# A change to a kernel

A Trainium2 kernel in raw Bass. Each change is traced through the code before it is run; then its result is given, and at the end why.

## The inputs

The reference program's inputs, by name, type and shape:

~~~text
L0_attn_u: float32 [8, 512, 512]
L0_attn_in_proj_w: float32 [2368, 512]
L0_attn_conv_w: float32 [1280, 4]
L0_attn_conv_b: float32 [1280]
L0_attn_dt_bias: float32 [64]
L0_attn_A_log: float32 [64]
L0_attn_D: float32 [64]
L0_attn_norm_weight: float32 [1024]
L0_attn_out_proj_w: float32 [512, 1024]
L0_ffn_gate_up_packed: int32 [2816, 64]
L0_ffn_gate_up_scales: float16 [4, 2816]
L0_ffn_down_packed: int32 [512, 176]
L0_ffn_down_scales: float16 [11, 512]
~~~

## The kernel

This version passes the check below. Parts that the changes do not touch are left out, as marked.

~~~python
from contextlib import ExitStack
import numpy as np
import concourse.bass as bass
from concourse import mybir
ALU = mybir.AluOpType
ACT = mybir.ActivationFunctionType
AX = mybir.AxisListType
F32 = mybir.dt.float32
F16 = mybir.dt.float16
BF16 = mybir.dt.bfloat16
I32 = mybir.dt.int32
U16 = mybir.dt.uint16
RMAX = bass.bass_isa.ReduceOp.max
P = 128
NB = 8
L = 512
DM = 512
KT = DM // P
DI = 1024
CT = DI // P
NH = 64
HD = DI // NH
NS = 128
NP = NH // 2
CH = 64
NC = L // CH
NG = 4
LH = L // 2
SLOTS = NC * NG
TT = L // P
TAPS = 4
IN_COLS = NH + 2 * NS + 2 * DI
# ... lines 33 to 38 stand in the diff
W_BLOCKS = [(0, NH + 2 * NS)] + [(NH + 2 * NS + i * 4 * P, 4 * P) for i in range(2 * DI // (4 * P))]
W_NEEDED = {"dt": 1, "x0": 2, "x4": 3, "z0": 4, "z4": 5}
DT_STEPS = 25
# ... lines 42 to 56 left out
IN_COL = {"dt": 0, "B": NH, "C": NH + NS}
IN_COL |= {f"x{i}": NH + 2 * NS + i * P for i in range(CT)}
IN_COL |= {f"z{i}": NH + 2 * NS + DI + i * P for i in range(CT)}
def need(eng, sem, value):
    if isinstance(value, int) and value <= 0:
        return
    eng.wait_ge(sem, value)
def banks_of(uses):
    return [i % 2 for i in range(len(uses))]
class Stage:
    def __init__(self, kind, b):
        self.kind = kind
        self.scan = b if kind != "pro" else None
        self.proj = {"pro": 0, "body": b + 1, "last": None}[kind]
        uses = {"pro": PRO_USES, "body": BODY_USES, "last": LAST_USES}
        uses = {k: u + [(SLOTS, name) for name in TAIL[k] if name[0] not in "ae" and name != "q3"] for k, u in uses.items()}
        self.uses, self.tail = uses[kind], TAIL[kind]
        pro, body = [[banks_of(uses[k]).count(i) for i in range(2)] for k in ("pro", "body")]
        self.base = [0, 0] if kind == "pro" else [b * body[i] + pro[i] for i in range(2)]
    def bank(self, name):
        at = [u for _, u in self.uses].index(name)
# ... lines 78 to 83 left out
        return Stage("pro", 0) if isinstance(self.scan, int) and self.scan == 0 else Stage("body", self.scan - 1)
    def last_z(self):
# ... lines 86 to 91 stand in the diff
    def step(self, ins, then=None):
        self.k += 1
        ins.then_inc(self.sem, 1)
        self.eng.wait_ge(self.sem, self.base + self.k)
        if then:
            then(self.eng)
    def end(self):
        assert self.k == self.per, (self.k, self.per)
def build(nc, u_t, u_tok, w_in_t, conv_w, conv_b, dt_bias, a_log, d_skip, norm_w, w_out_t,
          gu_words, gu_scales, dn_words, dn_scales, all_scales, c_sel, c_rhs, c_lhs, c_dec, c_ident, c_mask,
          c_shift, out, nb=NB):
    ctx = ExitStack()
    with ctx:
        def sem(name):
            return ctx.enter_context(nc.semaphore(name))
        cs_dram = nc.dram_tensor("cs_dram", [nb, 3 * NH, L], BF16, kind="Internal")
# ... lines 108 to 123 left out
        up_factor, dn_in_scale, down_undo = scal[:, 2:3], scal[:, 3:4], scal[:, 6:7]
# ... lines 125 to 191 left out
        fw_hi = sb("fw_hi", [P, 2, DEC], F16)
        fw_lo = sb("fw_lo", [P, 2, DEC], F16)
        p1.close()
        rooms = [(xs, k * XB_COLS) for k in range(KT - 1)] + [(pre, (CT - 1) * L)]
        w_xb, w_z = [[t[:, :, :].rearrange("p a b -> p (a b)")[:, at:at + n] for t, at in places]
                     for n, places in ((XB_COLS, rooms), (DI, [(zg, k * DI) for k in range(KT)]))]
        assert (KT - 1) * XB_COLS <= CT * L and XB_COLS <= 3 * L
        def w_src(k, col, n):
            return w_xb[k][:, col:col + n] if col < XB_COLS else w_z[k][:, col - XB_COLS:col - XB_COLS + n]
        p2 = ExitStack()
        def sb2(name, shape, dt=F32):
            return p2.enter_context(nc.sbuf_tensor(name, shape, dt))
        gu_w = sb2("gu_w", [P, KT, 2 * FI], F16)
# ... lines 205 to 220 stand in the diff
        junk = sb2("junk", [P, DM])
        ss2 = sb2("ss2", [P, 2])
        ms2 = sb2("ms2", [P, 2])
        ri2 = sb2("ri2", [P, 2])
        rk2 = sb2("rk2", [P, 2])
# ... lines 226 to 232 stand in the diff
        ps_d = [bank("ps_d0"), bank("ps_d1")]
        ps_t, ps_s, ps_yd, ps_yo = bank("ps_t"), bank("ps_s"), bank("ps_yd"), bank("ps_yo")
# ... lines 235 to 252 left out
        x1_out = [sem("x1_out0"), sem("x1_out1")]
# ... lines 254 to 300 left out
        xh_done = sem("xh_done")
        xl_done = sem("xl_done")
        gs_in = sem("gs_in")
        gs_done = sem("gs_done")
        gu_full = sem("gu_full")
        act_read = sem("act_read")
        dve_read = sem("dve_read")
        part_done = sem("part_done")
        sg_done = sem("sg_done")
        hf_done = sem("hf_done")
        hh_done = sem("hh_done")
        hl_done = sem("hl_done")
        dn_full = sem("dn_full")
        ss_done = sem("ss_done")
        ms_done = sem("ms_done")
        ri_done = sem("ri_done")
        o_chain = sem("o_chain")
        rs_done = sem("rs_done")
        o_done = sem("o_done")
        out_out = [sem("out_out0"), sem("out_out1")]
        W_STEPS = KT + 2
        N_GW = 16 * (W_STEPS + 3)
# ... lines 323 to 329 stand in the diff
        SLICE_G, SLICE_D = 2 * FI // NB, DM // NB
        assert SLICE_G == DEC and FT * SLICE_D == 2 * DEC
        fw_units = [("g", i) for i in range(KT)] + [("d", i) for i in range(2)]
        DECODE_AT = {"body": {21: [(0, 0), (0, 1)], 25: [(0, 2), (0, 3)], 27: [(1, 0), (1, 1)], 29: [(1, 2), (1, 3)]},
# ... lines 334 to 340 stand in the diff
        @block.sync
        def _(sp):
            def load_u(b, wait):
                if wait:
                    need(sp, u_hi_done, b * KT)
                    settled(sp)
                    need(sp, u_lo_done, b * KT)
                    settled(sp)
                    need(sp, u_max, b)
                    settled(sp)
                sp.dma_start(u32[:, :, :], u_t.rearrange("(k p) t -> p k t", p=P)[:, :, bass.ds(b * L, L)])\
                  .then_inc(u_in, 16)
            def store_parts(b):
                sp.wait_ge(dt_dve, (b + 1) * DT_STEPS)
                settled(sp)
# ... lines 356 to 403 left out
            def load_res(b, tt):
                need(sp, x1_out[tt % 2], b * 32 + 16 * (tt // 2))
                settled(sp)
                sp.dma_start(res[:, tt % 2, :], u_tok[bass.ds(b * L + tt * P, P), :]).then_inc(res_in[tt % 2], 16)
            def store_x1(b, tt):
                sp.wait_ge(x1_done, b * TT + tt + 1)
                settled(sp)
                sp.dma_start(x1_dram[bass.ds(b * L + tt * P, P), :], res[:, tt % 2, :]).then_inc(x1_out[tt % 2], 16)
            def load_fw(b, k):
# ... lines 413 to 422 left out
                for dst, src in loads:
                    sp.dma_start(dst, src).then_inc(fw_in[k % 2], 16)
            def store_fw(b, k):
# ... lines 426 to 428 left out
                if kind == "g":
                    sp.dma_start(gu_dram[i][:, bass.ds(b * SLICE_G, DEC)], fw_hi[:, k % 2, :]).then_inc(fw_out[k % 2], 16)
# ... lines 431 to 451 left out
            def load_weights(step):
                if step < KT:
                    cols = slice(0, SLICE_G * (nb - 1))
                    sp.dma_start(gu_w[:, step, cols], gu_dram[step][:, cols]).then_inc(gw_in, 16)
                else:
                    part, cols = step - KT, slice(0, SLICE_D * (nb - 1))
                    sp.dma_start((dn_hi, dn_lo)[part][:, :, cols], dn_dram[part][:, :, cols]).then_inc(gw_in, 16)
            def load_last_slices():
                cols = slice(SLICE_G * (nb - 1), SLICE_G * nb)
                sp.dma_start(gu_w[:, :, cols], gu_dram.rearrange("k p n -> p k n")[:, :, cols]).then_inc(gw_in, 16)
                cols = slice(SLICE_D * (nb - 1), SLICE_D * nb)
                for part in range(2):
                    sp.dma_start((dn_hi, dn_lo)[part][:, :, cols], dn_dram[part][:, :, cols]).then_inc(gw_in, 16)
            def load_xa(f):
                need(sp, tr_full, f * KT)
                settled(sp)
                sp.dma_start(xa[:, :, :], x1_dram[bass.ds(f * L, L), :].rearrange("(t p) n -> p t n", p=P)).then_inc(xa_in, 16)
            def ahead(st, n):
# ... lines 470 to 476 left out
                if n == 2 + W_STEPS:
                    for k in range(2):
                        sp.wait_ge(x1_out[k], 32)
# ... lines 480 to 528 left out
            for dst, src in small:
                sp.dma_start(dst, src).then_inc(small_in, 16)
            for k in range(KT):
                sp.dma_start(w_z[k], w_in_t[k * P:(k + 1) * P, XB_COLS:IN_COLS]).then_inc(w_z_in[k], 16)
            for dst, src in later:
                if src.dtype == U16:
                    src = src.bitcast(BF16)
                sp.dma_start(dst, src).then_inc(const_in, 16)
# ... lines 537 to 542 left out
            with sp.Fori(1, nb - 1) as i:
                body(Stage("body", i))
            body(Stage("last", nb - 1))
            for k in range(2):
                sp.wait_ge(x1_out[k], nb * 32)
            def load_xr(f, tt):
# ... lines 549 to 569 stand in the diff
        def _(pe):
            mm, tr = nc.tensor.matmul, nc.tensor.transpose
            def project(st, name):
# ... lines 573 to 580 left out
                col, m = IN_COL[name], (NH if name == "dt" else P)
                passes = [(w_hi, u_hi), (w_hi, u_lo), (w_lo, u_hi)]
                for k in range(KT):
                    for j, (w, u) in enumerate(passes):
# ... lines 585 to 587 left out
            def square_sum(st, tt):
                pe.wait_ge(sum_chain, (st.scan * NC + 2 * tt + 2) * 3)
                if tt == TT - 1:
                    pe.wait_ge(y1_done, (st.scan + 1) * 7)
                    mm(ps_yo[:, 0:1], ssum[:, tt * P:(tt + 1) * P], ones[:, :], start=True, stop=True).then_inc(q3_full, 1)
# ... lines 593 to 664 left out
            def turn(f, tiles):
                pe.wait_ge(xa_in, 16 * (f + 1))
                for i in tiles:
                    need(pe, xl_done, f * KT + i - 1)
                    for t in range(TT):
                        last = tr(ps_t2[i % 2][:, t * P:(t + 1) * P], xa[:, t, i * P:(i + 1) * P], ident[:, :])
                    last.then_inc(tr_full, 1)
# ... lines 672 to 688 left out
            def tail(st):
                if st.kind == "last":
                    pe.wait_ge(e_done, nb * SLOTS)
                    turn(0, range(KT))
                for name in st.tail:
                    if name[0] == "a":
                        aux(st.proj, 0, int(name[1]))
                    elif name[0] == "e":
# ... lines 697 to 703 left out
            pe.wait_ge(w_out_done, 1)
            body(Stage("body", 0))
# ... lines 706 to 749 stand in the diff
            for name in ("o2", "o3"):
                bk, _, full = end.bank(name)
                pe.wait_ge(in_free[bk], full)
# ... lines 753 to 762 stand in the diff
            def split_hi(b, before, tiles):
                act.wait_ge(u_scale, (b + 1) * 5)
# ... lines 765 to 767 left out
                for k in tiles:
                    ac(u_hi[:, k, :], u32[:, k, :], ACT.Identity, scale=uscale[:, 0:1]).then_inc(u_hi_done, 1)
            def take_dt(st):
# ... lines 771 to 773 left out
                for h in range(2):
                    last = ac(dta[h * NH:(h + 1) * NH, :], ps_in[bk][0:NH, h * LH:(h + 1) * LH], ACT.Identity,
                              bias=dtbias[:, 0:1], scale=uundo[0:NH, 0:1])
                last.then_inc(in_free[bk], 1)
            def exp_dt(b):
                act.wait_ge(dt_dve, b * DT_STEPS + 1)
                ac(dtb[:, :], dtb[:, :], ACT.Exp).then_inc(dt_act, 1)
            def exp_cs(b):
                act.wait_ge(dt_dve, b * DT_STEPS + 17)
                need(act, e_out, b * E_OUT)
                ac(ecs[:, :], dte[:, :], ACT.Exp).then_inc(ecs_done, 1)
                ac(ends[:, :], dte[:, CH - 1:LH:CH], ACT.Exp).then_inc(ends_done, 1)
            def ln_dt(b):
                act.wait_ge(dt_dve, b * DT_STEPS + 15)
                ac(dtc[:, :], dta[:, :], ACT.Ln).then_inc(dt_act, 1)
# ... lines 789 to 795 left out
            def silu_all(st):
# ... lines 797 to 802 left out
                ac(bc[:, :, :], pre[:, 0:2, :], ACT.Silu).then_inc(silu_done, 1)
                for h in range(2):
                    ac(xs[:, 4 * h:4 * h + 4, :], pre[:, 2 + 4 * h:6 + 4 * h, :], ACT.Silu).then_inc(silu_done, 1)
            def take_z(st, name):
# ... lines 807 to 814 left out
                ac(zg[:, int(name[1]), :], ps_in[bk][:, :], ACT.Silu, scale=uundo[:, 0:1]).then_inc(in_free[bk], 1)
# ... lines 816 to 838 left out
            def square(b, c):
                act.wait_ge(gate_done, b * NC + c + 1)
                need(act, sum_chain, (b * NC + c) * 3)
                ac(sq[:, :, :], zg[:, :, c * CH:(c + 1) * CH], ACT.Square).then_inc(sq_done, 1)
            def exp_group(b, n):
# ... lines 844 to 846 left out
                ac(decay[:, n % NG, :, :].rearrange("p a b -> p (a b)"), ps_d[n % 2][:, :], ACT.Exp).then_inc(e_done, 1)
            def body(st):
                b = st.scan
                for n in range(SLOTS):
# ... lines 851 to 861 left out
                        exp_dt(st.proj)
                    if st.proj is not None and n == 20:
# ... lines 864 to 879 stand in the diff
                    order.remove("z3")
                    order.insert(order.index("z4"), "z3")
                for name in order:
# ... lines 883 to 887 left out
                    elif name[0] == "a":
                        aux(st.proj, 0, int(name[1]))
                    elif name[0] == "e":
                        exp_group(st.proj, int(name[1]))
                    elif name[0] == "z":
                        take_z(st, name)
            def weights_hi(block):
                col, n = W_BLOCKS[block]
                for k in range(KT):
                    ac(w_hi[:, k, col:col + n], w_src(k, col, n), ACT.Identity, scale=w_in_scale).then_inc(w_hi_done, 1)
            act.wait_ge(small_in, N_SMALL)
            ac(aneg[:, :], aneg[:, :], ACT.Exp).then_inc(pro_act, 1)
# ... lines 900 to 921 left out
            tail(pro)
            body(Stage("body", 0))
# ... lines 924 to 977 stand in the diff
            def measure_u(b):
                dve.wait_ge(u_in, (b + 1) * 16)
                need(dve, u_all, b)
                v.tensor_reduce(umax[:, :], u32[:, :, :], AX.XY, ALU.max, apply_absolute_value=True).then_inc(u_max, 1)
            def scale_u(b, before):
                ch = Chain(dve, u_scale, 5, b)
# ... lines 984 to 995 left out
            def split_lo(b, tiles):
                for k in tiles:
                    dve.wait_ge(u_hi_done, b * KT + k + 1)
                    v.scalar_tensor_tensor(u_lo[:, k, :], u32[:, k, :], uscale[:, 0:1], u_hi[:, k, :],
                                           ALU.mult, ALU.subtract).then_inc(u_lo_done, 1)
# ... lines 1001 to 1056 left out
            def decode(b, k, part):
# ... lines 1058 to 1075 left out
                elif kind == "d":
                    need(dve, fw_out[k % 2], b * FW_DMA + 16 * (k // 2))
                    ch.step(v.tensor_copy(fw_hi[:, k % 2, :], fw_w[:, :]))
                    v.tensor_tensor(fw_lo[:, k % 2, :], fw_w[:, :], fw_hi[:, k % 2, :], ALU.subtract).then_inc(fw_done, 1)
# ... lines 1080 to 1087 left out
            def add_state(b, c, h2):
                def part(ap):
# ... lines 1090 to 1092 left out
                if c == 0:
                    need(dve, yo_full, b * 7)
                    v.tensor_copy(part(state[:, :]), new).then_inc(s_add, 1)
                else:
                    dve.wait_ge(sd_done, b * 6 + c)
                    dve.wait_ge(yo_full, b * 7 + c)
                    v.tensor_tensor(part(state[:, :]), new, part(state_d[:, :]), ALU.add).then_inc(s_add, 1)
            def flat(ap):
                return ap.rearrange("p a b -> p (a b)")
            def y_before(b, c):
                if c > 0:
# ... lines 1104 to 1110 left out
                    v.tensor_tensor(y[:, c % 2, :, :], y[:, c % 2, :, :], yoff[:, :, :], ALU.add).then_inc(y2_done, 1)
            def y_all(b, c):
# ... lines 1113 to 1115 left out
                v.tensor_tensor(flat(y[:, c % 2, :, :]), ps_yd[:, :], flat(y[:, c % 2, :, :]), ALU.add).then_inc(y_done, 1)
            def mean_square(st, tt):
# ... lines 1118 to 1124 left out
                v.tensor_scalar(msv[:, tt:tt + 1], src[:, 0:1], 1.0 / DI, 1e-5, ALU.mult, ALU.add).then_inc(free, 1)
            def norm_tile(st, tt):
# ... lines 1127 to 1134 left out
                v.scalar_tensor_tensor(res[:, i, :], ps_in[bk][:, :], rinv[:, tt:tt + 1], res[:, i, :],
                                       ALU.mult, ALU.add).then_inc(in_free[bk], 1)
                dve.wait_ge(in_free[bk], full)
                ch.step(v.bn_stats(bn[:, i, :], res[:, i, :]), settled)
                ch.step(v.bn_aggr(mv[:, i, :], bn[:, i, :]))
                v.tensor_scalar(mv[:, i, 1:2], mv[:, i, 1:2], 1e-5, None, ALU.add).then_inc(ln_chain, 1)
            def norm_tile_end(st, tt):
                b, i = st.scan, tt % 2
                dve.wait_ge(rstd_done, b * TT + tt + 1)
                v.tensor_scalar(res[:, i, :], res[:, i, :], mv[:, i, 0:1], rstd[:, i:i + 1],
                                ALU.subtract, ALU.mult).then_inc(x1_done, 1)
            def use_in(st, slot):
                for name in st.at(slot):
                    if name in CONV_TILES:
                        taps(st, name)
                    elif name[0] == "q":
                        mean_square(st, int(name[1]))
                    elif name[0] == "o":
# ... lines 1153 to 1162 stand in the diff
                mixing(b, 0)
                mixing(b, 1)
                for n in range(SLOTS):
# ... lines 1166 to 1191 left out
                    for k, part in DECODE_AT[st.kind].get(n, []):
                        decode(b, k, part)
                y_all(b, NC - 1)
                norm_tile_end(st, TT - 2)
# ... lines 1196 to 1202 stand in the diff
                                    ALU.mult, ALU.mult).then_inc(gs_done, 1)
                use_in(st, SLOTS)
# ... lines 1205 to 1207 left out
                for k in DECODE_LATE[st.kind]:
                    for part in range(4):
                        decode(b, k, part)
            ch = Chain(dve, pro_dve, W_SCALED, 0)
# ... lines 1212 to 1240 left out
            def weights_lo(block):
                col, n = W_BLOCKS[block]
                for k in range(KT):
                    dve.wait_ge(w_hi_done, KT * block + k + 1)
                    v.scalar_tensor_tensor(w_lo[:, k, col:col + n], w_src(k, col, n), w_in_scale,
                                           w_hi[:, k, col:col + n], ALU.mult, ALU.subtract).then_inc(w_lo_done, 1)
# ... lines 1247 to 1270 left out
            last.then_inc(w_out_done, 1)
            body(Stage("body", 0))
# ... lines 1273 to 1308 stand in the diff
                v.tensor_scalar(ms2[:, i:i + 1], ss2[:, i:i + 1], 1.0 / DM, 1e-6, ALU.mult, ALU.add).then_inc(ms_done, 1)
            def residual(f, tt):
                i = tt % 2
                ch = Chain(dve, o_chain, 20, f)
                ch.k = 5 * tt
                dve.wait_ge(ri_done, f * TT + tt + 1)
                ch.step(v.tensor_scalar(rk2[:, i:i + 1], ri2[:, i:i + 1], down_undo, None, ALU.mult))
# ... lines 1316 to 1321 stand in the diff
            def normed(f, tt):
                i = tt % 2
# ... lines 1324 to 1347 stand in the diff
            def reduce_u(b):
                pool.wait_ge(u_max, b + 1)
                need(pool, u_scale, b * 5)
                settled(pool)
                g_.partition_all_reduce(umax_all[:, :], umax[:, :], P, RMAX).then_inc(u_all, 1)
            def to_end(b, n):
# ... lines 1354 to 1358 left out
                pairs = slice(g * CT, (g + 1) * CT)
                g_.tensor_tensor(xend[:, pairs, :], xpad[:, c % 2, pairs, :],
# ... lines 1361 to 1373 left out
            def gate(st, c):
# ... lines 1375 to 1379 left out
                g_.tensor_tensor(zg[:, :, t], y[:, c % 2, :, :], zg[:, :, t], ALU.mult).then_inc(gate_done, 1)
# ... lines 1381 to 1388 left out
            def root(st, tt):
# ... lines 1390 to 1394 left out
                g_.tensor_tensor(rinv[:, tt:tt + 1], msv[:, tt:tt + 1], half[:, :], ALU.pow).then_inc(rinv_done, 1)
            def ln_root(b, tt):
                pool.wait_ge(ln_chain, b * 12 + 3 * tt + 3)
                g_.tensor_tensor(rstd[:, tt % 2:tt % 2 + 1], mv[:, tt % 2, 1:2], half[:, :], ALU.pow).then_inc(rstd_done, 1)
            def body(st):
# ... lines 1400 to 1420 left out
                gate(st, NC - 1)
# ... lines 1422 to 1426 left out
            g_.memset(xpad[:, :, :, :], 0.0).then_inc(pro_pool, 1)
            reduce_u(0)
            pool.wait_ge(pro_dve, MAXES_READY)
            g_.partition_all_reduce(maxes_all[:, :], maxes[:, :], P, RMAX).then_inc(pro_pool, 1)
            reduce_u(1)
            body(Stage("body", 0))
# ... lines 1433 to 1454 stand in the diff
                g_.tensor_tensor(ri2[:, i:i + 1], ms2[:, i:i + 1], half[:, :], ALU.pow).then_inc(ri_done, 1)
            def root_of_var(f, tt):
# ... lines 1457 to 1473 stand in the diff
    import concourse.bacc as bacc
    from concourse.bass_utils import run_bass_kernel_spmd
# ... lines 1476 to 1481 left out
    args.append(nc.dram_tensor("out", [NB * L, DM], F32, kind="ExternalOutput").ap())
    build(nc, *args)
    result = run_bass_kernel_spmd(nc, [arrays], core_ids=[0])
    return result.results[0]["out"].reshape(NB, L, DM)
def lay_out(u, w_in, conv_w, conv_b, dt_bias, a_log, d, norm_w, w_out, gu, gu_s, dn, dn_s):
# ... lines 1487 to 1491 left out
    zs, xb, ds = w_in[:DI], w_in[DI:2 * DI + 2 * NS], w_in[2 * DI + 2 * NS:]
# ... lines 1493 to 1536 left out
~~~

## The check

Each version is built for the chip and then run in the instruction-level simulator with its race detector on. The run must end, and the outputs must be finite and agree with the reference within bounds. A version can fail by a data race, a semaphore race, a deadlock, NaN or inf, wrong values, a read of memory that it has not written, or a refusal by the build. The simulator fills memory that was never written with NaN and refuses most reads of bytes that still belong to an earlier tile.

## Change 1, to the kernel above

~~~diff
--- before.py
+++ after.py
@@ -33,6 +33,10 @@
 FI = 1408
 FT = FI // P
 GU_SCALES = KT * 2 * FI // P
+GU_ORDER = [("g", 0), ("g", 2), ("u", 0), ("u", 2), ("g", 1), ("g", 3), ("u", 1), ("u", 3)]
+UE = len(GU_ORDER)
+UNITS = FT * UE
+TILE_UNITS = UNITS // TT
 ALL_SCALES = GU_SCALES + FT * DM // P
 MAXES_READY, W_SCALED = 2, 6
 XB_COLS = NH + 2 * NS + DI
@@ -86,6 +90,34 @@
         found = [self.bank(f"z{i}") for i in (CT - 2, CT - 1)]
         assert found[0][0] != found[1][0]
         return [(bk, full) for bk, _, full in found]
+class Period:
+    def __init__(self, f, par, at):
+        self.f, self.d, self.par = f, f - 1, par
+        self.gate, self.down, self.older, self.next = at < NB, 1 <= at <= NB, at >= 2, at + 1 < NB
+        self.first = at == 0
+    def tiles(self, u, lag):
+        at = u - lag
+        if self.older and at == 0:
+            return [(self.d - 1, TT - 1)]
+        if self.down and at > 0 and at % TILE_UNITS == 0:
+            return [(self.d, at // TILE_UNITS - 1)]
+        return []
+    def index(self, m):
+        return self.f * FT + m
+    def buf(self, m):
+        return (self.par + m) % 2
+    def hidden(self, m):
+        if m == 0:
+            return (1 - self.par, FT - 1) if self.down else None
+        return (self.par, m - 1) if self.gate else None
+def periods(eng, run):
+    for at in range(2):
+        run(Period(at, at, at))
+    with eng.Fori(1, NB // 2 - 1) as i:
+        for par in range(2):
+            run(Period(2 * i + par, par, 2 + par))
+    for at in range(NB - 2, NB + 2):
+        run(Period(at, at % 2, at))
 class Chain:
     def __init__(self, eng, sem, per, b):
         self.eng, self.sem, self.per, self.base, self.k = eng, sem, per, b * per, 0
@@ -205,16 +237,16 @@
         dn_hi = sb2("dn_hi", [P, FT, DM], F16)
         dn_lo = sb2("dn_lo", [P, FT, DM], F16)
         xa = sb2("xa", [P, TT, DM])
-        xt_hi = sb2("xt_hi", [P, KT, L], F16)
-        xt_lo = sb2("xt_lo", [P, KT, L], F16)
+        xt_hi0 = sb2("xt_hi0", [P, KT, L], F16)
+        xt_lo0 = sb2("xt_lo0", [P, KT, L], F16)
         gs16 = sb2("gs16", [P, KT, 2 * FT], F16)
         gs = sb2("gs", [P, KT, 2 * FT])
         gate_sum = sb2("gate_sum", [P, 2, L])
         up_sum = sb2("up_sum", [P, 2, L])
         gate_part = sb2("gate_part", [P, 2, L])
         up_part = sb2("up_part", [P, 2, L])
-        h_hi = sb2("h_hi", [P, FT, L], F16)
-        h_lo = sb2("h_lo", [P, FT, L], F16)
+        h_hi0 = sb2("h_hi0", [P, FT, L], F16)
+        h_lo0 = sb2("h_lo0", [P, FT, L], F16)
         sg = sb2("sg", [P, 2, L])
         hf = sb2("hf", [P, 2, L])
         xr = sb2("xr", [P, 2, DM])
@@ -226,7 +258,12 @@
         bn2 = sb2("bn2", [P, 2, 6])
         mv2 = sb2("mv2", [P, 2, 2])
         rs2 = sb2("rs2", [P, 2])
+        xt_hi1 = sb2("xt_hi1", [P, KT, L], F16)
+        xt_lo1 = sb2("xt_lo1", [P, KT, L], F16)
+        h_hi1 = sb2("h_hi1", [P, FT, L], F16)
+        h_lo1 = sb2("h_lo1", [P, FT, L], F16)
         p2.close()
+        xt_hi, xt_lo, h_hi, h_lo = (xt_hi0, xt_hi1), (xt_lo0, xt_lo1), (h_hi0, h_hi1), (h_lo0, h_lo1)
         def bank(name):
             return ctx.enter_context(nc.psum_tensor(name, [P, 512], F32))
         ps_in = [bank("ps_in0"), bank("ps_in1")]
@@ -323,7 +360,9 @@
         FW_DMA, FW_STEPS = 16 * 4, 4 * KT + 6 * 2
         def fw_dmas(k):
             return 16 * (k // 2 + 1) + 16 * (k >= KT)
-        GU_ORDER = [("g", 0), ("g", 1), ("u", 0), ("u", 1), ("g", 2), ("u", 2), ("g", 3), ("u", 3)]
+        TURN_AT = [12 + TILE_UNITS * i for i in range(KT)]
+        TILE_MMS = 3 * FT
+        assert UNITS % TT == 0 and 2 * TILE_MMS == 3 * TILE_UNITS
         N_SMALL, N_CONST = 16 * 5, 16 * 17
         PARTS_OUT = 16 * 18
         E_OUT, EBC_IN = 16 * 8, 16 * 8
@@ -334,7 +373,7 @@
                      "last": {n: [(n // 4, n % 4)] for n in range(24)}}
         DECODE_LATE = {"body": [2, 3, 4, 5], "last": []}
         ps_t2, ps_n = ps_d, [ps_yd, ps_yo]
-        ps_gu = [ps_yd] + ps_d + ps_in + [ps_t, ps_s, ps_yo]
+        ps_gu = ps_in + [ps_t, ps_s]
         block = ctx.enter_context(nc.Block())
         def settled(eng):
             eng.sem_inc(passed, 1)
@@ -549,21 +588,25 @@
                 need(sp, out_out[tt % 2], f * 32 + 16 * (tt // 2))
                 settled(sp)
                 sp.dma_start(xr[:, tt % 2, :], x1_dram[bass.ds(f * L + tt * P, P), :]).then_inc(xr_in[tt % 2], 16)
-            def ffn(f, last):
-                load_xr(f, 0)
-                load_xr(f, 1)
-                if not last:
-                    load_xa(f + 1)
-                for tt in range(TT):
-                    sp.wait_ge(o_done, f * TT + tt + 1)
-                    settled(sp)
-                    sp.dma_start(out[bass.ds(f * L + tt * P, P), :], xr[:, tt % 2, :]).then_inc(out_out[tt % 2], 16)
-                    if tt < 2:
-                        load_xr(f, tt + 2)
-            ffn(0, False)
-            with sp.Fori(1, nb - 1) as f:
-                ffn(f, False)
-            ffn(nb - 1, True)
+            def store_out(f, tt):
+                sp.wait_ge(o_done, f * TT + tt + 1)
+                settled(sp)
+                sp.dma_start(out[bass.ds(f * L + tt * P, P), :], xr[:, tt % 2, :]).then_inc(out_out[tt % 2], 16)
+            def ffn(p):
+                if p.down:
+                    load_xr(p.d, 0)
+                if p.older:
+                    store_out(p.d - 1, TT - 1)
+                if p.down:
+                    load_xr(p.d, 1)
+                if p.next:
+                    load_xa(p.f + 1)
+                if p.down:
+                    for tt in range(TT - 1):
+                        store_out(p.d, tt)
+                        if tt < TT - 2:
+                            load_xr(p.d, tt + 2)
+            periods(sp, ffn)
             for k in range(2):
                 sp.wait_ge(out_out[k], nb * 32)
         @block.tensor
@@ -706,44 +749,41 @@
             with pe.Fori(1, nb - 1) as i:
                 body(Stage("body", i))
             body(Stage("last", nb - 1))
-            def gate_up(f):
-                pe.wait_ge(xh_done, (f + 1) * KT)
-                pe.wait_ge(xl_done, (f + 1) * KT)
-                for m in range(FT):
-                    for e, (which, g) in enumerate(GU_ORDER):
-                        need(pe, act_read if e < 4 else dve_read, (f * FT + m - 1) * 4 + e % 4 + 1)
-                        if m == 0 and e in (0, 7):
-                            need(pe, o_chain, (f * TT - (2 if e == 0 else 1)) * 5 + 2)
-                        col = (FI if which == "u" else 0) + m * P
-                        for j, x in enumerate((xt_hi, xt_lo)):
-                            last = mm(ps_gu[e][:, :], gu_w[:, g, col:col + P], x[:, g, :], start=(j == 0), stop=(j == 1))
-                        last.then_inc(gu_full, 1)
-            def turn_next(f, last, tiles):
-                if not last:
-                    pe.wait_ge(act_read, (f + 1) * FT * 4 - 1)
-                    turn(f + 1, tiles)
-            def down(f, final):
-                for tt in range(TT):
-                    if tt == 1:
-                        turn_next(f, final, (2, 3))
-                    if tt == 0:
-                        pe.wait_ge(act_read, (f + 1) * FT * 4 - 3)
-                    if tt == 1:
-                        pe.wait_ge(dve_read, (f + 1) * FT * 4)
-                    need(pe, o_chain, (f * TT + tt - 1) * 5 - 3)
-                    t = slice(tt * P, (tt + 1) * P)
-                    for k in range(FT):
-                        if tt == 0:
-                            pe.wait_ge(hh_done, f * FT + k + 1)
-                            pe.wait_ge(hl_done, f * FT + k + 1)
-                        for j, (h, w) in enumerate(((h_hi, dn_hi), (h_hi, dn_lo), (h_lo, dn_hi))):
-                            last = mm(ps_n[tt % 2][:, :], h[:, k, t], w[:, k, :],
-                                      start=(k == 0 and j == 0), stop=(k == FT - 1 and j == 2))
+            def gate_up(p, u):
+                m, e = divmod(u, UE)
+                which, g = GU_ORDER[e]
+                need(pe, dve_read if e % 2 else act_read, p.f * (UNITS // 2) + (u - len(ps_gu)) // 2 + 1)
+                col = (FI if which == "u" else 0) + m * P
+                for j, x in enumerate((xt_hi, xt_lo)):
+                    last = mm(ps_gu[u % len(ps_gu)][:, :], gu_w[:, g, col:col + P], x[p.par][:, g, :],
+                              start=(j == 0), stop=(j == 1))
+                last.then_inc(gu_full, 1)
+            def down(p, at):
+                d, par = p.d, 1 - p.par
+                tt, step = divmod(at, TILE_MMS)
+                k, j = divmod(step, 3)
+                if step == 0:
+                    need(pe, o_chain, (d * TT + tt - 2) * 5 + 2)
+                if tt == 0 and j == 0:
+                    pe.wait_ge(hh_done, d * FT + k + 1)
+                    pe.wait_ge(hl_done, d * FT + k + 1)
+                h, w = ((h_hi, dn_hi), (h_hi, dn_lo), (h_lo, dn_hi))[j]
+                last = mm(ps_n[tt % 2][:, :], h[par][:, k, tt * P:(tt + 1) * P], w[:, k, :],
+                          start=(step == 0), stop=(step == TILE_MMS - 1))
+                if step == TILE_MMS - 1:
                     last.then_inc(dn_full, 1)
-            def ffn(f, last):
-                gate_up(f)
-                turn_next(f, last, (0, 1))
-                down(f, last)
+            def ffn(p):
+                if p.gate:
+                    pe.wait_ge(xh_done, (p.f + 1) * KT)
+                    pe.wait_ge(xl_done, (p.f + 1) * KT)
+                for u in range(UNITS):
+                    if p.gate:
+                        gate_up(p, u)
+                    if p.down:
+                        for at in range(3 * u // 2, 3 * (u + 1) // 2):
+                            down(p, at)
+                    if p.next and u in TURN_AT:
+                        turn(p.f + 1, [TURN_AT.index(u)])
             end = Stage("last", nb - 1)
             pe.wait_ge(t_free, nb * NC * NA)
             pe.wait_ge(s_add, nb * 14)
@@ -753,10 +793,7 @@
             pe.wait_ge(y_done, nb * NC)
             pe.wait_ge(q3_free, nb)
             pe.wait_ge(gw_in, N_GW)
-            ffn(0, False)
-            with pe.Fori(1, nb - 1) as f:
-                ffn(f, False)
-            ffn(nb - 1, True)
+            periods(pe, ffn)
         @block.scalar
         def _(act):
             ac = nc.scalar.activation
@@ -864,16 +901,16 @@
                         exp_cs(st.proj)
                         ln_dt(st.proj)
                 tail(st)
-            def turn(f, tiles):
+            def turn(f, par, tiles):
                 for i in tiles:
                     act.wait_ge(tr_full, f * KT + i + 1)
                     if i == 0:
-                        need(act, gu_full, f * FT * 8)
-                    ac(xt_hi[:, i, :], ps_t2[i % 2][:, :], ACT.Copy, scale=1024.0).then_inc(xh_done, 1)
+                        need(act, gu_full, (f - 1) * UNITS)
+                    ac(xt_hi[par][:, i, :], ps_t2[i % 2][:, :], ACT.Copy, scale=1024.0).then_inc(xh_done, 1)
             def tail(st):
                 if st.kind == "last":
                     act.wait_ge(dt_dve, nb * DT_STEPS)
-                    turn(0, range(KT))
+                    turn(0, 0, range(KT))
                     square(st.scan, NC - 1)
                 order = list(st.tail)
                 if "z3" in order:
@@ -924,54 +961,61 @@
             with act.Fori(1, nb - 1) as i:
                 body(Stage("body", i))
             body(Stage("last", nb - 1))
-            def read(f, m, e, dst):
+            def read(p, u):
+                m, e = divmod(u, UE)
                 which, g = GU_ORDER[e]
-                act.wait_ge(gu_full, (f * FT + m) * 8 + e + 1)
+                at, i = p.index(m), p.buf(m)
+                act.wait_ge(gu_full, p.f * UNITS + u + 1)
+                if e == 0:
+                    dst = gate_sum
+                    need(act, sg_done, at - 1)
+                elif e == 2:
+                    dst = up_sum
+                    need(act, hf_done, at - 1)
+                elif e == 4:
+                    dst = gate_part
+                    need(act, part_done, (at - 2) * 2 + 1)
+                else:
+                    dst = up_part
+                    need(act, part_done, (at - 1) * 2)
                 ch = (FT if which == "u" else 0) + m
-                ac(dst[:, m % 2, :], ps_gu[e][:, :], ACT.Identity, scale=gs[:, g, ch:ch + 1]).then_inc(act_read, 1)
-            def hidden(f, first):
-                for m in range(FT + 2):
-                    at = f * FT + m
-                    if m < FT:
-                        need(act, sg_done, at - 1)
-                        read(f, m, 0, gate_sum)
-                        need(act, part_done, (at - 2) * 2 + 1)
-                        read(f, m, 1, gate_part)
-                        need(act, hf_done, at - 1)
-                        read(f, m, 2, up_sum)
-                        need(act, part_done, (at - 1) * 2)
-                        read(f, m, 3, up_part)
-                    if m == 1 and first:
-                        for k in range(2):
-                            act.wait_ge(x1_out[k], nb * 32)
-                    if 1 <= m <= FT:
-                        act.wait_ge(dve_read, (at - 1) * 4 + 3)
-                        need(act, hf_done, at - 2)
-                        ac(sg[:, (m - 1) % 2, :], gate_sum[:, (m - 1) % 2, :], ACT.Silu).then_inc(sg_done, 1)
-                    if m >= 2:
-                        act.wait_ge(hf_done, at - 1)
-                        if m == 2:
-                            need(act, dn_full, f * TT)
-                        ac(h_hi[:, m - 2, :], hf[:, (m - 2) % 2, :], ACT.Copy).then_inc(hh_done, 1)
-            def squares(f, last):
-                for tt in range(TT):
-                    if tt == 1 and not last:
-                        turn(f + 1, (2, 3))
-                    act.wait_ge(dn_full, f * TT + tt + 1)
-                    need(act, ms_done, f * TT + tt - 1)
-                    need(act, ss_done, f * TT + tt)
-                    ac(junk[:, :], ps_n[tt % 2][:, :], ACT.Square, scale=down_undo,
-                       accum_out=ss2[:, tt % 2:tt % 2 + 1]).then_inc(ss_done, 1)
-            def ffn(f, first, last):
-                hidden(f, first)
-                if not last:
-                    turn(f + 1, (0, 1))
-                squares(f, last)
+                ac(dst[:, i, :], ps_gu[u % len(ps_gu)][:, :], ACT.Identity, scale=gs[:, g, ch:ch + 1]).then_inc(act_read, 1)
+            def silu(p, m):
+                at, i = p.index(m) - 1, p.buf(m - 1)
+                act.wait_ge(part_done, at * 2 + 1)
+                need(act, hf_done, at - 1)
+                ac(sg[:, i, :], gate_sum[:, i, :], ACT.Silu).then_inc(sg_done, 1)
+            def hidden_hi(p, m):
+                at, i = p.index(m) - 1, p.buf(m - 1)
+                par, k = p.hidden(m)
+                act.wait_ge(hf_done, at + 1)
+                if m == 1:
+                    need(act, dn_full, (p.f - 1) * TT)
+                ac(h_hi[par][:, k, :], hf[:, i, :], ACT.Copy).then_inc(hh_done, 1)
+            def squares(d, tt):
+                act.wait_ge(dn_full, d * TT + tt + 1)
+                need(act, ms_done, d * TT + tt - 1)
+                need(act, ss_done, d * TT + tt)
+                ac(junk[:, :], ps_n[tt % 2][:, :], ACT.Square, scale=down_undo,
+                   accum_out=ss2[:, tt % 2:tt % 2 + 1]).then_inc(ss_done, 1)
+            def ffn(p):
+                for u in range(UNITS):
+                    m, e = divmod(u, UE)
+                    if p.gate and e % 2 == 0:
+                        read(p, u)
+                    if e == 2 and p.hidden(m):
+                        if p.first and m == 1:
+                            for k in range(2):
+                                act.wait_ge(x1_out[k], nb * 32)
+                        silu(p, m)
+                    if e == 6 and p.hidden(m):
+                        hidden_hi(p, m)
+                    for d, tt in p.tiles(u, 0):
+                        squares(d, tt)
+                    if p.next and u - 2 in TURN_AT:
+                        turn(p.f + 1, 1 - p.par, [TURN_AT.index(u - 2)])
             act.wait_ge(gs_done, 1)
-            ffn(0, True, False)
-            with act.Fori(1, nb - 1) as f:
-                ffn(f, False, False)
-            ffn(nb - 1, False, True)
+            periods(act, ffn)
         @block.vector
         def _(dve):
             v = nc.vector
@@ -1153,10 +1197,10 @@
                         if int(name[1]) == TT - 1:
                             mean_square(st, TT - 1)
                         norm_tile(st, int(name[1]))
-            def turn(f, tiles):
+            def turn(f, par, tiles):
                 for i in tiles:
                     dve.wait_ge(xh_done, f * KT + i + 1)
-                    v.scalar_tensor_tensor(xt_lo[:, i, :], ps_t2[i % 2][:, :], 1024.0, xt_hi[:, i, :],
+                    v.scalar_tensor_tensor(xt_lo[par][:, i, :], ps_t2[i % 2][:, :], 1024.0, xt_hi[par][:, i, :],
                                            ALU.mult, ALU.subtract).then_inc(xl_done, 1)
             def body(st):
                 b = st.scan
@@ -1196,7 +1240,7 @@
                 use_in(st, SLOTS - 1)
                 if st.kind == "last":
                     dve.wait_ge(parts_out, nb * PARTS_OUT)
-                    turn(0, range(KT))
+                    turn(0, 0, range(KT))
                     dve.wait_ge(gs_in, 16)
                     v.tensor_scalar(gs[:, :, 0:FT], gs16[:, :, 0:FT], 2.0 ** -10, None, ALU.mult)
                     v.tensor_scalar(gs[:, :, FT:2 * FT], gs16[:, :, FT:2 * FT], up_factor, inv2[:, 1:2],
@@ -1273,36 +1317,22 @@
             with dve.Fori(1, nb - 1) as i:
                 body(Stage("body", i))
             body(Stage("last", nb - 1))
-            def read(f, m, e):
+            def read(p, u):
+                m, e = divmod(u, UE)
                 which, g = GU_ORDER[e]
-                at = f * FT + m
-                dve.wait_ge(gu_full, at * 8 + e + 1)
-                if g == 2:
-                    dve.wait_ge(part_done, at * 2 + 1 + (which == "u"))
-                else:
-                    dve.wait_ge(dve_read, at * 4 + e - 5)
-                acc = (up_sum if which == "u" else gate_sum)[:, m % 2, :]
+                dve.wait_ge(gu_full, p.f * UNITS + u + 1)
+                dve.wait_ge(act_read, p.f * (UNITS // 2) + u // 2 + 1)
+                acc = {1: gate_sum, 3: up_sum, 5: gate_part, 7: up_part}[e][:, p.buf(m), :]
                 ch = (FT if which == "u" else 0) + m
-                v.scalar_tensor_tensor(acc, ps_gu[e][:, :], gs[:, g, ch:ch + 1], acc, ALU.mult, ALU.add)\
+                v.scalar_tensor_tensor(acc, ps_gu[u % len(ps_gu)][:, :], gs[:, g, ch:ch + 1], acc, ALU.mult, ALU.add)\
                     .then_inc(dve_read, 1)
-            def hidden(f, first):
-                for m in range(FT + 1):
-                    if m < FT:
-                        read(f, m, 4)
-                        read(f, m, 5)
-                    if m == 1 and not first:
-                        normed(f - 1, TT - 1)
-                    if m >= 1:
-                        at = f * FT + m - 1
-                        dve.wait_ge(dve_read, at * 4 + 4)
-                        dve.wait_ge(sg_done, at + 1)
-                        need(dve, hh_done, at - 1)
-                        need(dve, hl_done, at - 1)
-                        v.tensor_tensor(hf[:, (m - 1) % 2, :], up_sum[:, (m - 1) % 2, :], sg[:, (m - 1) % 2, :],
-                                        ALU.mult).then_inc(hf_done, 1)
-                    if m < FT:
-                        read(f, m, 6)
-                        read(f, m, 7)
+            def hidden(p, m):
+                at, i = p.index(m) - 1, p.buf(m - 1)
+                dve.wait_ge(sg_done, at + 1)
+                dve.wait_ge(part_done, at * 2 + 2)
+                need(dve, hh_done, at - 1)
+                need(dve, hl_done, at - 1)
+                v.tensor_tensor(hf[:, i, :], up_sum[:, i, :], sg[:, i, :], ALU.mult).then_inc(hf_done, 1)
             def mean_square2(f, tt):
                 i = tt % 2
                 dve.wait_ge(ss_done, f * TT + tt + 1)
@@ -1316,6 +1346,10 @@
                 dve.wait_ge(xr_in[i], f * 32 + 16 * (tt // 2) + 16)
                 ch.step(v.scalar_tensor_tensor(xr[:, i, :], ps_n[i][:, :], rk2[:, i:i + 1], xr[:, i, :],
                                                ALU.mult, ALU.add))
+            def spread(f, tt):
+                i = tt % 2
+                ch = Chain(dve, o_chain, 20, f)
+                ch.k = 5 * tt + 2
                 ch.step(v.bn_stats(bn2[:, i, :], xr[:, i, :]), settled)
                 ch.step(v.bn_aggr(mv2[:, i, :], bn2[:, i, :]))
                 v.tensor_scalar(mv2[:, i, 1:2], mv2[:, i, 1:2], 1e-5, None, ALU.add).then_inc(o_chain, 1)
@@ -1324,24 +1358,24 @@
                 dve.wait_ge(rs_done, f * TT + tt + 1)
                 v.tensor_scalar(xr[:, i, :], xr[:, i, :], mv2[:, i, 0:1], rs2[:, i:i + 1],
                                 ALU.subtract, ALU.mult).then_inc(o_done, 1)
-            def norms(f, last):
-                for tt in range(TT):
-                    if tt == 1 and not last:
-                        turn(f + 1, (2, 3))
-                    mean_square2(f, tt)
-                    residual(f, tt)
-                    if tt < TT - 1:
-                        normed(f, tt)
-            def ffn(f, first, last):
-                hidden(f, first)
-                if not last:
-                    turn(f + 1, (0, 1))
-                norms(f, last)
-            ffn(0, True, False)
-            with dve.Fori(1, nb - 1) as f:
-                ffn(f, False, False)
-            ffn(nb - 1, False, True)
-            normed(nb - 1, TT - 1)
+            def ffn(p):
+                for u in range(UNITS):
+                    m, e = divmod(u, UE)
+                    if p.gate and e % 2 == 1:
+                        read(p, u)
+                    if e == 5 and p.hidden(m):
+                        hidden(p, m)
+                    for d, tt in p.tiles(u, 3):
+                        mean_square2(d, tt)
+                    for d, tt in p.tiles(u, 7):
+                        residual(d, tt)
+                    for d, tt in p.tiles(u, 9):
+                        spread(d, tt)
+                    for d, tt in p.tiles(u, 13):
+                        normed(d, tt)
+                    if p.next and u - 5 in TURN_AT:
+                        turn(p.f + 1, 1 - p.par, [TURN_AT.index(u - 5)])
+            periods(dve, ffn)
         @block.gpsimd
         def _(pool):
             g_ = nc.gpsimd
@@ -1433,22 +1467,17 @@
             with pool.Fori(1, nb - 1) as i:
                 body(Stage("body", i))
             body(Stage("last", nb - 1))
-            def hidden(f, first):
-                for m in range(FT + 2):
-                    at = f * FT + m
-                    if m < FT:
-                        for i, (to, part) in enumerate(((gate_sum, gate_part), (up_sum, up_part))):
-                            pool.wait_ge(act_read, at * 4 + 2 * i + 2)
-                            g_.tensor_tensor(to[:, m % 2, :], to[:, m % 2, :], part[:, m % 2, :], ALU.add)\
-                                .then_inc(part_done, 1)
-                    if m == 0 and not first:
-                        root_of_var(f - 1, TT - 1)
-                    if m >= 2:
-                        pool.wait_ge(hh_done, at - 1)
-                        if m == 2:
-                            need(pool, dn_full, f * TT)
-                        g_.tensor_tensor(h_lo[:, m - 2, :], hf[:, (m - 2) % 2, :], h_hi[:, m - 2, :], ALU.subtract)\
-                            .then_inc(hl_done, 1)
+            def add_part(p, m, to, part, i):
+                at, buf = p.index(m), p.buf(m)
+                pool.wait_ge(dve_read, at * 4 + 3 + i)
+                g_.tensor_tensor(to[:, buf, :], to[:, buf, :], part[:, buf, :], ALU.add).then_inc(part_done, 1)
+            def hidden_lo(p, m):
+                at, i = p.index(m) - 1, p.buf(m - 1)
+                par, k = p.hidden(m)
+                pool.wait_ge(hh_done, at + 1)
+                if m == 1:
+                    need(pool, dn_full, (p.f - 1) * TT)
+                g_.tensor_tensor(h_lo[par][:, k, :], hf[:, i, :], h_hi[par][:, k, :], ALU.subtract).then_inc(hl_done, 1)
             def root_of_y(f, tt):
                 i = tt % 2
                 pool.wait_ge(ms_done, f * TT + tt + 1)
@@ -1457,17 +1486,20 @@
                 i = tt % 2
                 pool.wait_ge(o_chain, f * 20 + 5 * tt + 5)
                 g_.tensor_tensor(rs2[:, i:i + 1], mv2[:, i, 1:2], half[:, :], ALU.pow).then_inc(rs_done, 1)
-            def ffn(f, first):
-                hidden(f, first)
-                for tt in range(TT):
-                    root_of_y(f, tt)
-                    if tt < TT - 1:
-                        root_of_var(f, tt)
-            ffn(0, True)
-            with pool.Fori(1, nb - 1) as f:
-                ffn(f, False)
-            ffn(nb - 1, False)
-            root_of_var(nb - 1, TT - 1)
+            def ffn(p):
+                for u in range(UNITS):
+                    m, e = divmod(u, UE)
+                    for d, tt in p.tiles(u, 3):
+                        root_of_y(d, tt)
+                    for d, tt in p.tiles(u, 11):
+                        root_of_var(d, tt)
+                    if p.gate and e == 5:
+                        add_part(p, m, gate_sum, gate_part, 0)
+                    if p.gate and e == 7:
+                        add_part(p, m, up_sum, up_part, 1)
+                    if e == 7 and p.hidden(m):
+                        hidden_lo(p, m)
+            periods(pool, ffn)
 def kernel(L0_attn_u, L0_attn_in_proj_w, L0_attn_conv_w, L0_attn_conv_b, L0_attn_dt_bias, L0_attn_A_log,
            L0_attn_D, L0_attn_norm_weight, L0_attn_out_proj_w, L0_ffn_gate_up_packed, L0_ffn_gate_up_scales,
            L0_ffn_down_packed, L0_ffn_down_scales):
~~~

### Trace

1. The diff, hunk by hunk.
- Constants: `GU_ORDER` moves up and is reordered. UE=8, UNITS=88, TILE_UNITS=22.
- `Period`/`periods`: ten periods. At 0 and 1 are static, `Fori(1, 3)` covers f=2..5, then 6..9 are static. Period f does gate/up of f, down of f-1, and the last tile of f-2.
- SBUF: `xt_*` and `h_*` are renamed `…0`, with second copies `…1` at the end of p2.
- `TURN_AT`=[12,34,56,78], TILE_MMS=33. `ps_gu` shrinks to ps_in0, ps_in1, ps_t, ps_s.
- SP: `store_out` split off; new order of xr loads, xa loads and stores.
- PE: `gate_up(p,u)` interleaved with `down(p,at)` and single-tile turns.
- ACT: even units, silu, hidden_hi, squares, turns.
- DVE: odd units, hidden, and norm steps at lags 3, 7, 9, 13; turns at lag 5.
- Pool: add_part, hidden_lo, and roots at lags 3 and 11.

2. SBUF. The growth is 2·4096 + 2·11264 = 30720 bytes per partition. The sizes that would complete a total are among the lines left out, so no total is formed. First writes: `xt_hi1` is written by ACT at u=14 of period 0, after ACT's wait `act.wait_ge(x1_out[k], nb * 32)` at u=10. `xt_lo1` waits on `xh_done`. `h_hi1` comes in period 1, and `h_lo1` waits on `hh_done`. All come after the last mixing output is stored, so older tenants of those bytes on that path are finished.

3. PSUM banks. `ps_gu` (4), `ps_t2` = ps_d (2) and `ps_n` = ps_yd, ps_yo (2) are disjoint. Before `periods(pe, ffn)`, PE waits on `t_free`, `s_add`, `y_done`, `q3_free` and `in_free`, which free the old uses. Unit u reuses the bank of u-4. For u=5: `dve_read` ≥ (1)//2+1 = 1, the read of unit 1. For f=1, u=0: `act_read` ≥ 44-2+1 = 43, the read of unit 84 of f=0. For u=1: -3//2 = -2, so 43 again, unit 85 on DVE. The banks close.

4. Is the double buffering of sums right across features? Index at = 11f+m and buffer (par+m)%2 have equal parity because 11 is odd. `gate_sum` is rewritten after `sg_done` at-1 (silu of at-2); `up_sum` after `hf_done` at-1; `gate_part` after `part_done` (at-2)*2+1; `up_part` after (at-1)*2. Pool adds at `dve_read` at*4+3 and +4, after e=5 and e=7, and DVE's four reads per m come in that order. `hf` waits for `hh_done` and `hl_done` at-1. These counts agree.

5. h buffers. For m=1 `need(act, dn_full, (p.f - 1) * TT)` covers all tiles of f-2, the last reader of the same parity. Pool has the same wait. k=10 of f-1 is written at m=0 of period f, with index 11f-1 and parity 1-par, matching `h[par]` in `down` with par = 1-p.par. PE needs k=10 at step 30, unit 20; ACT makes it at u=6 and Pool at u=7.

6. Down schedule. Unit u issues steps 3u//2 to 3(u+1)//2-1; u=0 gives step 0, u=21 gives 31 and 32, u=87 gives 130 and 131. Tile 0 ends at u=21, and ACT squares it at u=22. Tile 3 ends at u=87, and its square comes at u=0 of the next period through `older`. The bank wait `(d * TT + tt - 2) * 5 + 2` is the residual of the tile two before, which itself follows the square through `ri_done`, `ms_done` and `ss_done`. Tile 1 in period f starts at u=22 and needs the previous tile 3's residual at DVE u=7. That closes.

7. The o_chain split: `residual` makes steps 1 and 2, `spread` sets `ch.k = 5 * tt + 2` and makes steps 3 to 5. No other tile's steps fall between lags 7 and 9, since tiles are 22 units apart. Pool's root at lag 11 waits on step 5. Counts agree.

8. SP queue, period by period.
Period 0: `load_xa(1)`.
Period 1: load_xr(0,0), load_xr(0,1), load_xa(2), then stores of (0,0), (0,1), (0,2) with the loads of (0,2), (0,3). Store (0,2) needs `normed(0,2)` at DVE u=66+13=79 of period 1. This ends.
Period 2 (f=2, d=1, older and next true): `load_xr(1,0)` needs `out_out[0]` ≥ 32, met by (0,0) and (0,2). Then `store_out(p.d - 1, TT - 1)` is (0,3): `sp.wait_ge(o_done, f * TT + tt + 1)` = 4. Only after that come `load_xr(1,1)` and `load_xa(3)`.

9. Suspicion: does PE need `load_xa(3)` before `o_done` can reach 4? PE in period 2 at u=12 is in `TURN_AT`, so after `gate_up(p, 12)` and its down steps it runs `turn(3, [0])`, whose first line is `pe.wait_ge(xa_in, 16 * (f + 1))` = 64. Loads of xa so far are blocks 0, 1 and 2, 16 each: 48. The fourth is `load_xa(3)`, behind SP's wait for `o_done` ≥ 4.

10. Who raises `o_done` to 4? `normed(0, 3)`, in DVE's loop under `p.tiles(u, 13)`. With `older` true and at = u-13 = 0, it runs in period 2 at u=13. The same trip first runs `if p.gate and e % 2 == 1: read(p, u)`; u=13 gives m=1, e=5, odd, gate true. That read does `dve.wait_ge(gu_full, p.f * UNITS + u + 1)` = 176+14 = 190.

11. `gu_full` rises once per gate/up unit on PE. PE has issued u=0..12 of period 2, so it stands at 176+13 = 189. The 190th comes from `gate_up(p, 13)`, after the turn that waits for `xa_in` 64. The cycle is: PE (xa_in) → SP (o_done 4) → DVE (gu_full 190) → PE.

12. Can another path break it? `load_xa` is the printed incrementer of `xa_in`, and earlier turns consume exactly 16 per block. SP's waits are in queue order, so `load_xa(3)` cannot pass the store's wait. DVE's normed cannot pass its read in queue order. Block 0's tile 3 has no other normed call. Period 1 escapes because `older` is false there, so `load_xa(2)` has no store ahead of it.

13. Remaining place, the turns: `act` waits `gu_full` (f-1)*UNITS before rewriting the other xt copy, which is the end of gate/up of its last reader. PE's `ps_t2` reuse waits `xl_done`. These close.

14. Weighing: the printed orders of the first two periods are consistent and no race was found in them. In period 2, the first trip of the loop over f, three engines wait on each other whatever the timing, because each wait sits before the increment the next needs. The forecast is a hang at `turn(3, [0])` on PE.

Verdict before the run: it deadlocks (chance of passing: 3 in 100).

### Result

The version deadlocked.

~~~text
DeadlockException: Deadlock detected!
simulate(): machine quiescent with 6 timeline(s) still parked — deadlock:
  Core 0: SP waits for DVE, DVE waits for PE, PE waits for SP.
  The program has branches, so an instruction said to be still to come may never run.
  Core 0: SP is stuck at I-1120 (EventSemaphore, just before kernel.py:594): o_done (Sem196) is 3 and must be >= 4. DVE I-12924 (TensorScalarPtr, kernel.py:1359) would add 1, but comes 6 instructions after I-12909, where DVE is stuck; 20 more instructions would add to it.
  Core 0: DVE is stuck at I-12909 (RegisterAlu, just before kernel.py:1327): gu_full (Sem182) is 189 and must be >= 190. PE I-5138 (Matmult, kernel.py:758) adds 1 on each pass of its loop, and PE is stuck in that loop at I-5251; 351 more instructions would add to it.
  Core 0: PE is stuck at I-5251 (RegisterAlu, just before kernel.py:713): xa_in (Sem174) is 48 and must be >= 64. SP I-1151 (DMACopy, kernel.py:507) would add 16, but comes 9 instructions after I-1120, where SP is stuck; 2 more instructions would add to it.
  Core 0: ACT is stuck at I-9088 (EventSemaphore, just before kernel.py:982): gu_full (Sem182) is 189 and must be >= 191. PE I-5138 (Matmult, kernel.py:758) adds 1 on each pass of its loop, and PE is stuck in that loop at I-5251; 351 more instructions would add to it.
  Core 0: PL is stuck at I-15699 (TensorTensor, kernel.py:1473): dve_read (Sem184) is 94 and must be >= 95. DVE I-12820 (TensorScalarPtr, kernel.py:1327) adds 1 on each pass of its loop, and DVE is stuck in that loop at I-12909; 175 more instructions would add to it.
~~~

## Trying a fix

Steps 8 to 11 found this fault: `o_done` 3 of 4, `gu_full` 189 of 190 and `xa_in` 48 of 64 are its SP, DVE and PE waits. A repair can issue `load_xa(p.f + 1)` ahead of the older store; `load_xr(p.d, 1)` stays behind that store, whose `xr` half it refills.

~~~diff
--- before.py
+++ after.py
@@ -596,11 +596,10 @@
                 if p.down:
                     load_xr(p.d, 0)
+                if p.next:
+                    load_xa(p.f + 1)
                 if p.older:
                     store_out(p.d - 1, TT - 1)
                 if p.down:
                     load_xr(p.d, 1)
-                if p.next:
-                    load_xa(p.f + 1)
-                if p.down:
                     for tt in range(TT - 1):
                         store_out(p.d, tt)
~~~

`load_xa(p.f + 1)` needs `tr_full` at (f+1)*KT, reached at u=78 of the previous period, and `load_xr(p.d, 0)` needs only stores SP has already issued. PE's turn at u=12 then no longer depends on `normed` at u=13. Semaphore totals and space do not change. `load_xr(p.d, 1)` still precedes its use at u=51. The later periods never ran, so a hidden race or a left-out wait is the remaining risk; a pass is likely. Chance of passing: 86 in 100.

The patched version passed the check.

The run confirms the cure on the simulator; the patched version was not run on a chip. Nothing is quieted and no wait is added: only the issue order on SP changes. The forecast's "reached at u=78 of the previous period" fails for period 0, where `turn(0, range(KT))` in the tail meets the wait of `load_xa(1)`. No part of the change is given up, and the printed lines show no second such place.

## Why change 1 failed

The deciding rule is that a queue stops at an unmet wait, so a load placed behind a wait is not issued until the wait is met. It comes from the code and the message.

Before the change, the store of the previous block's last tile also stood ahead of `load_xa(f + 1)`, at the end of the preceding `ffn`. PE ran `turn_next` only after all of `gate_up(f)`, so DVE reached `normed(f - 1, TT - 1)` without that load. A chip would hang too: the Trainium skill's page on debugging hangs lists unsatisfiable semaphore waits as a cause (not run).

The trace in hindsight. Steps 8 to 11 decided it, and they hold. Step 2 formed no SBUF total because the sizes are left out; the build reached simulation and the patched version passed with the same buffers, which settles space. In that pass the simulator also found no fault in what steps 3 to 7 and 13 cover: banks, sums, h buffers, chain counts and turns. It does not prove each of them alone. The trace named no second fault.

To carry over. When phases are software-pipelined across engines, walk each in-order queue through every kind of period, and above all through the first one in which every conditional branch is active. Check that no prefetch stands behind a wait that can be met only after the prefetched data has been used. A prefetch may stand behind a store's wait when the store's producer does not depend on that prefetch.
